# A change to a kernel

A Trainium2 kernel in Tile. Each change is traced through the code before it is run; then its result is given, and at the end why.

## The inputs

From the reference program:

~~~python
kernel_name = 'mk_conv_preact_d4_conv_nchw128_c5f77c'
~~~

The reference program's inputs, by name, type and shape:

~~~text
x: float32 [8, 128, 56, 56]
L0_conv_W_qkv: float32 [128, 384]
L0_conv_b_qkv: float32 [384]
L0_conv_lepe_w: float32 [128, 1, 3, 3]
L0_conv_lepe_b: float32 [128]
L0_conv_W_o: float32 [128, 128]
L0_conv_b_o: float32 [128]
L1_conv_gamma: float32 [128]
L1_conv_beta: float32 [128]
L1_conv_w_in: float32 [256, 128]
L1_conv_b_in: float32 [256]
L1_conv_w_ih: float32 [512, 256]
L1_conv_b_ih: float32 [512]
L1_conv_w_hh: float32 [512, 512]
L1_conv_b_hh: float32 [512]
L1_conv_w_out: float32 [128, 512]
L1_conv_b_out: float32 [128]
L2_conv_w3: float32 [128, 128, 3, 3]
L2_conv_w1: float32 [128, 128]
L2_conv_b: float32 [128, 128]
L3_conv_w1: float32 [128, 128, 3, 3]
L3_conv_w2: float32 [128, 128, 3, 3]
L3_conv_gamma1: float32 [128]
L3_conv_beta1: float32 [128]
L3_conv_mean1: float32 [128]
L3_conv_var1: float32 [128]
L3_conv_gamma2: float32 [128]
L3_conv_beta2: float32 [128]
L3_conv_mean2: float32 [128]
L3_conv_var2: float32 [128]
~~~

## The kernel

This version passes the check below. Parts that the changes do not touch are left out, as marked.

~~~python
import itertools
from contextlib import ExitStack
import numpy as np
import concourse.bass as bass
import concourse.tile as tile
from concourse import mybir
from concourse._compat import with_exitstack
F32 = mybir.dt.float32
I32 = mybir.dt.int32
U32 = mybir.dt.uint32
AF = mybir.ActivationFunctionType
ALU = mybir.AluOpType
AX = mybir.AxisListType
PSUM = bass.MemoryType.PSUM
P = 128
B = 8
HW = 56
NPX = HW * HW
NW = 7
WS = 8
NWIN = NW * NW
WPX = WS * WS
BLK = NW * WPX
NBLK = NPX // BLK
# ... lines 25 to 27 left out
KI, KH = RIN // P, RH // P
PW = HW + 2
EPS = 1e-5
NCH = 17
TC = 186
LEAD = NCH * TC - NPX
WARM = 56
CL = P // 4
VECTORS = (("gamma", 1), ("beta", 1), ("b_in", KI), ("b_ih", KH), ("b_hh", KH), ("b_out", 1))
SEAM = 4e-6
@with_exitstack
def conv_stack_kernel(ctx: ExitStack, tc: tile.TileContext, a: dict, out: bass.AP):
    nc = tc.nc
    const = ctx.enter_context(tc.tile_pool(name="const", bufs=1))
    xpool = ctx.enter_context(tc.tile_pool(name="x", bufs=1))
    small = ctx.enter_context(tc.tile_pool(name="small", bufs=2))
    dram = ctx.enter_context(tc.tile_pool(name="dram", bufs=1, space=bass.MemoryType.DRAM))
    X = xpool.tile([P, B, NPX], F32, name="X")
    xkeep = dram.tile([B, P, NPX], F32, name="xkeep")
    def load_const(name, shape, pool=None):
# ... lines 48 to 50 left out
    def load_x(b, lo, hi, engine):
        cols = slice(lo * BLK, hi * BLK)
        engine.dma_start(X[:, b, cols], a["x"][b][:, cols])
    for lo, hi in ((0, 2), (2, 4), (4, 6), (6, 7)):
# ... lines 55 to 58 left out
    root = const.tile([P, 1], F32, name="root")
# ... lines 60 to 62 left out
    def inv_std(var, n, name):
        sd = small.tile([P, n], F32, name=f"sd_{name}", tag=f"sd{n}")
        nc.scalar.activation(sd, var, AF.Sqrt, bias=eps)
# ... lines 66 to 68 left out
    def channel_stats(b, mv, name):
        st = small.tile([P, NBLK, 6], F32, name=f"st_{name}", tag="st")
        for i in range(NBLK):
            nc.vector.bn_stats(st[:, i, :], X[:, b, i * BLK : (i + 1) * BLK])
        nc.vector.bn_aggr(mv, st.rearrange("p i s -> p (i s)"))
    def group_stats(mean, var, n, psum, tag, name):
        pm = psum.tile([P, n], F32, name=f"pm_{name}", tag=tag)
        nc.tensor.matmul(pm, gavg, mean, start=True, stop=True)
        gm = small.tile([P, n], F32, name=f"gm_{name}", tag=f"gm{n}")
# ... lines 78 to 86 left out
    def group_norm(b, psum, tag, name, mv=None):
        if mv is None:
            mv = small.tile([P, 2], F32, name=f"mv_{name}", tag="mv")
            channel_stats(b, mv, name)
        gm, _, pv = group_stats(mv[:, 0:1], mv[:, 1:2], 1, psum, tag, name)
        _, r = inv_std(pv, 1, name)
        return gm, r
    keep = ctx.enter_context(tc.tile_pool(name="keep", bufs=1))
    broken = keep.tile([1, 1], I32, name="broken")
    held = keep.tile([P, KH * (NCH - 1) * B // 16], F32, name="held")
    between = ExitStack()
    samp = between.enter_context(tc.tile_pool(name="samp", bufs=2))
    with ExitStack() as l0:
# ... lines 100 to 119 left out
        for lo, hi in ((0, 4), (4, 7)):
# ... lines 121 to 140 left out
        qs, ks, selrs, v3s, lepes, os_, st1, norms = {}, {}, {}, {}, {}, {}, {}, {}
        later, tails = [], []
        def fill(pe, end=None, scalar=False):
# ... lines 144 to 154 left out
        def measure(b):
            st = norms[b] = {}
            mv = small.tile([P, 2], F32, name=f"mv0_{b}", tag="mv0", bufs=3)
            stt = small.tile([P, NBLK, 6], F32, name=f"st0_{b}", tag="st0", bufs=3)
            def stats(i):
                nc.vector.bn_stats(stt[:, i, :], X[:, b, i * BLK : (i + 1) * BLK])
                if i == NBLK - 1:
                    nc.vector.bn_aggr(mv, stt.rearrange("p i s -> p (i s)"))
            def mean_mm():
                st["pm"] = psum([P, 1], f"pm0_{b}")
                nc.tensor.matmul(st["pm"], gavg, mv[:, 0:1], start=True, stop=True)
            def mean_end():
                st["gm"] = small.tile([P, 1], F32, name=f"gm0_{b}", tag="gm0", bufs=4)
                nc.vector.tensor_copy(st["gm"], st["pm"])
                d = small.tile([P, 1], F32, name=f"d0_{b}", tag="d0")
                nc.vector.tensor_sub(d, mv[:, 0:1], st["gm"])
                st["e"] = small.tile([P, 1], F32, name=f"e0_{b}", tag="e0")
                nc.vector.tensor_mul(st["e"], d, d)
                nc.vector.tensor_add(st["e"], st["e"], mv[:, 1:2])
            def var_mm():
                st["pv"] = psum([P, 1], f"pv0_{b}")
                nc.tensor.matmul(st["pv"], gavg, st["e"], start=True, stop=True)
            def first_root():
                sd = small.tile([P, 1], F32, name="sd0", tag="sd1")
# ... lines 179 to 181 left out
                st["off"] = small.tile([P, 1], F32, name="off", tag="off", bufs=1)
                nc.vector.tensor_scalar(st["off"], st["gm"], st["r"], -1.0, ALU.mult, ALU.mult)
# ... lines 184 to 197 left out
        def preparation(b):
            st = norms.pop(b)
            xm = samp.tile([P, NWIN], F32, name=f"xm_{b}", tag="xm", bufs=1)
            first = samp.tile([P, NWIN, WPX], F32, name="vp_first", tag="kT") if b == 0 else None
# ... lines 202 to 209 left out
                    nc.vector.tensor_scalar(dst, src, st["gm"], st["r"], ALU.subtract, ALU.mult)
            def sums(i):
                wins = slice(i * NW, (i + 1) * NW)
                nc.vector.tensor_reduce(xm[:, wins], xw[:, wins, :], AX.X, ALU.add)
            def normal(i):
                normalise(i)
                sums(i)
# ... lines 217 to 266 left out
                    nc.tensor.matmul(st["pw"][:, s], wqkv[:, s * P : (s + 1) * P], xm, start=True, stop=True)
# ... lines 268 to 271 left out
                    nc.vector.tensor_scalar(t, st["pw"][:, s], mul, bias, ALU.mult, ALU.add)
# ... lines 273 to 297 left out
        def queries(b, i):
# ... lines 299 to 302 left out
            def end():
# ... lines 304 to 309 left out
        def neighbours(b, i):
            t = strip.tile([3 * CL, 4, (WS + 2) * PW], F32, name=f"v3_{b}_{i}", tag="v3", bufs=1)
            flat = vimg[b % 2].rearrange("(g c) u v -> c g (u v)", c=CL)
# ... lines 313 to 318 left out
        def depthwise(b, i):
            st = {}
            def mm():
                rows = v3s.pop((b, i)).rearrange("p g (u v) -> p g u v", v=PW)
# ... lines 323 to 329 left out
            def end():
# ... lines 331 to 340 left out
        def project(b, i):
            st, cols = {}, slice(i * BLK, (i + 1) * BLK)
            def mm():
                st["py"] = ps_p.tile([P, BLK], F32, name=f"py_{b}_{i}", tag="pp")
# ... lines 345 to 347 left out
            def end():
                nc.vector.scalar_tensor_tensor(X[:, b, cols], st["py"], bo, X[:, b, cols], ALU.add, ALU.add)
                later.append(lambda: nc.gpsimd.dma_start(xkeep[b][:, cols], X[:, b, cols]))
                tails.append(stats)
            def stats():
                if i == 0:
                    st1[b] = small.tile([P, NBLK, 6], F32, name=f"st1_{b}", tag="st1")
                nc.vector.bn_stats(st1[b][:, i, :], X[:, b, cols])
                if i == NW - 1:
                    nc.vector.bn_aggr(mv1[:, b, :], st1[b].rearrange("p i s -> p (i s)"))
# ... lines 358 to 474 left out
        END, FIRST = B * NWIN // 2, -2
        LIGHT, ONE, LONG = range(3)
        MANY = 11
# ... lines 478 to 482 left out
        def job(ready, due, get, scalar=False, size=ONE, name=None, behind=()):
# ... lines 484 to 488 left out
        ET = mybir.EngineType
        order = l0.enter_context(ExitStack())
        order.enter_context(tc.manual_schedule(engines={ET.PE, ET.Activation, ET.DVE, ET.Pool}))
# ... lines 492 to 499 left out
        stats, mean, var = made[measure, 0] = measure(0)
# ... lines 501 to 507 left out
        _, keys, image, pixels, means, route, normalise, sums = made[preparation, 0] = preparation(0)
# ... lines 509 to 527 left out
        def second():
# ... lines 529 to 544 left out
        for b in range(1, B):
            at = [FIRST + 1] * NBLK if b == 1 else [pair_of(b - 2, 0) + i for i in range(NBLK)]
# ... lines 547 to 554 left out
            at = [pair_of(b - 1, i * NW) - 6 for i in range(NBLK)]
            if b == 1:
                at = [max(t, 2 + 2 * i) for i, t in enumerate(at)]
# ... lines 558 to 569 left out
        for p in range(FIRST, END + 6):
# ... lines 571 to 573 left out
            one = next((t for t in ready if not t[4]), None)
            if long:
                one, two = one if len(ready) > MANY else None, long
            else:
                two = next((t for t in ready if t is not one), None)
# ... lines 579 to 630 left out
        for p in range(FIRST, END + 6):
            now, then = 0 <= p < END, 0 <= p + 1 < END
            one, two, light = (t and t[3]() for t in plan[p])
# ... lines 634 to 664 left out
        for _ in range(n):
            nc.tensor.matmul(t, gavg, gavg, start=True, stop=True)
    with ExitStack() as l1:
        c1 = l1.enter_context(tc.tile_pool(name="c1", bufs=1))
        pre = ExitStack()
        ps_1 = pre.enter_context(tc.tile_pool(name="ps_1", bufs=1, space=PSUM))
        whh, wih, win_t, wout = weights
        at = np.cumsum([0] + [n for _, n in VECTORS])
        gamma, beta, bin_, bih, bhh, bout = (vecs[:, lo:hi] for lo, hi in zip(at, at[1:]))
        borders = pre.enter_context(ExitStack())
        borders.enter_context(tc.manual_schedule(engines={mybir.EngineType.PE}))
# ... lines 676 to 684 left out
        gm, d, pv = group_stats(mean, var, B, ps_1, "pa", "l1")
        warm(14, ps_1, "pa")
        sd, r = inv_std(pv, B, "l1")
# ... lines 688 to 700 left out
        vb = c1.tile([P, 1], F32, name="vb1")
# ... lines 702 to 710 left out
        row = fast.enter_context(tc.tile_pool(name="row", bufs=2))
        ps_r = fast.enter_context(tc.tile_pool(name="ps_r", bufs=2, space=PSUM))
        ps_a = fast.enter_context(tc.tile_pool(name="ps_a", bufs=2, space=PSUM))
        def pieces(t):
            c = 0 if t >= LEAD else 1
            at = c * TC + t - LEAD
# ... lines 717 to 720 left out
        tiles = [rest[:, :, lo:hi] for lo, hi in zip(cuts, cuts[1:])]
        tiles.insert(-1, own_[:, : cuts[-2] - LEAD])
        tiles.append(own_[:, cuts[-2] - LEAD :])
        def stats(j):
            nc.vector.bn_stats(st2[:, j, :], tiles[j])
# ... lines 726 to 731 left out
        def prepare(s):
            xn = row.tile([P, 2, NCH, B], F32, name=f"xn_{s}", tag="xn")
            engine = nc.gpsimd if s else nc.vector
            for t in range(2):
                c, src = pieces(pixel(s) + t)
                if c:
                    nc.gpsimd.memset(xn[:, t, :c], 0.0)
                nc.gpsimd.tensor_tensor(
                    xn[:, t, c:], src,
                    ctr.rearrange("p (o b) -> p o b", o=1).broadcast_to((P, NCH - c, B)), ALU.subtract,
                )
                engine.tensor_tensor(
                    xn[:, t, c:], xn[:, t, c:],
                    scl.rearrange("p (o b) -> p o b", o=1).broadcast_to((P, NCH - c, B)), ALU.mult,
                )
            inp = row.tile([P, KI, 2, NCH, B], F32, name=f"inp_{s}", tag="inp")
            for m in range(KI):
                pi = ps_a.tile([P, 2, NCH, B], F32, name=f"pi_{s}_{m}", tag="pi")
                nc.tensor.matmul(pi, win_t[:, m * P : (m + 1) * P], xn, start=True, stop=True)
                th = row.tile([P, 2, NCH, B], F32, name=f"th_{s}_{m}", tag="th")
                nc.scalar.activation(th, pi, AF.Tanh, bias=bine[:, m : m + 1])
                nc.vector.scalar_tensor_tensor(
                    inp[:, m], pi, bine[:, m : m + 1], th, ALU.add, ALU.subtract,
                )
            return inp
# ... lines 757 to 760 left out
        def step(s, x, prev, hs, between=None):
            ps = [ps_r.tile([P, 2, NCH, B], F32, name=f"ps_{s}_{f}", tag=f"ps{f}") for f in range(2)]
            fresh = known(s) is None
# ... lines 764 to 777 left out
            if s < WARM:
                g = row.tile([P, KH, NCH, B], F32, name=f"gk_{s}", tag="gk", bufs=4)
                for m in range(KH):
                    nc.vector.tensor_scalar(g[:, m], ps[m // 2][:, m % 2], bg[:, m : m + 1], None, ALU.add)
# ... lines 782 to 785 left out
            for f in range(2):
                if prev:
                    mm(f, (2, 3), True)
                if fresh:
                    for i in range(2):
                        m = 2 * f + i
                        nc.scalar.activation(hs[f][:, s % 2, i], ps[f][:, i], AF.Tanh, bias=bg[:, m : m + 1])
                else:
                    v = row.tile([P, 2, NCH, B], F32, name=f"v_{s}_{f}", tag=f"v{f}")
                    nc.vector.tensor_tensor(v, ps[f], x[:, 2 * f : 2 * f + 2], ALU.add)
                    nc.scalar.activation(hs[f][:, s % 2], v, AF.Tanh)
        def outputs(s, hs):
            po = ps_a.tile([P, 2, NCH, B], F32, name=f"po_{s}", tag="po")
            def part(ks):
                for k in ks:
                    nc.tensor.matmul(po, wout[:, k, :], hs[k // 2][:, :, k % 2], start=(k == 0), stop=(k == KH - 1))
            def end():
                part((2, 3))
                for t in range(2):
                    c, dst = pieces(pixel(s) + t)
                    nc.vector.scalar_tensor_tensor(dst, po[:, t, c:], bout, dst, ALU.add, ALU.add)
            return [lambda: part((0, 1)), end]
        with tc.manual_schedule(engines={mybir.EngineType.PE}):
            END = WARM + TC
            x, prev, todo = prepare(0), None, []
            done = cuts[1:-1]
            for s in range(0, END, 2):
                hs = [row.tile([P, 2, 2, NCH, B], F32, name=f"hs{f}_{s}", tag=f"hs{f}", bufs=3) for f in range(2)]
                for t in range(2):
                    if known(s) is not None:
                        x = recall(s + t)
                    if todo:
                        todo.pop(0)()
                    step(s + t, x, hs if t else prev, hs)
                    if t == 0 and s + 2 < END and known(s + 2) is None:
                        nxt = prepare(s + 2)
# ... lines 822 to 824 left out
                if done and s >= WARM and pixel(s) > done[0] + 1:
                    stats(len(cuts) - 2 - len(done))
                    if len(done) == 1:
                        stats(len(cuts) - 2)
                    done.pop(0)
                x, prev = nxt, hs
                if s >= WARM:
                    todo = outputs(s, hs)
                if s + 2 == WARM:
                    first = [row.tile([P, 2, 2, NCH, B], F32, name=f"first{f}", tag=f"hs{f}", bufs=3) for f in range(2)]
                    for f in range(2):
                        nc.vector.tensor_copy(first[f][:, 1, :, 1:, :], hs[f][:, 1, :, : NCH - 1, :])
                        nc.gpsimd.memset(first[f][:, 1, :, 0, :], 0.0)
                        nc.gpsimd.tensor_copy(seam[:, 2 * f : 2 * f + 2], hs[f][:, 1, :, : NCH - 1, :])
                    prev = first
# ... lines 840 to 842 left out
            for j in range(len(tiles) - 2, len(tiles)):
                stats(j)
# ... lines 845 to 851 left out
        while part.shape[1] > held.shape[1]:
            half = part.shape[1] // 2
            out_ = part[:, :half] if half > held.shape[1] else held
            nc.gpsimd.tensor_tensor(out_, part[:, :half], part[:, half:], ALU.mult)
            part = out_
        nc.scalar.activation(root, prev[1][:, 1, 1, 0, 0:1], AF.Sqrt, bias=eps, scale=0.0)
        fast.close()
    between.close()
    def convolutions(held=None):
        with ExitStack() as l2:
            c2 = l2.enter_context(tc.tile_pool(name="c2", bufs=1))
            few = l2.enter_context(tc.tile_pool(name="few", bufs=2))
            ps_g = l2.enter_context(tc.tile_pool(name="ps_g", bufs=2, space=PSUM))
            def padded(pool, name, shape):
                p = pool.tile(shape, F32, name=name, tag=name)
                if len(shape) == 3:
                    nc.gpsimd.memset(p[:, 0:PW:PW - 1, :], 0.0)
                    nc.gpsimd.memset(p[:, :, 0:PW:PW - 1], 0.0)
                else:
                    nc.gpsimd.memset(p[:, :, 0:PW:PW - 1, :], 0.0)
                return p
            pad3 = padded(c2, "pad3", [P, PW, PW])
            p2 = ExitStack()
            pool2 = p2.enter_context(tc.tile_pool(name="pool2", bufs=1))
            ps_c = p2.enter_context(tc.tile_pool(name="ps_c", bufs=4, space=PSUM))
            pads = [pad3, padded(pool2, "pad2", [P, PW, PW])]
            g3 = pool2.tile([3 * CL, 4, PW * PW], F32, name="g3")
# ... lines 879 to 883 left out
            nc.sync.dma_start(m1, a["m1"])
            bmat = pool2.tile([P, P], F32, name="bmat")
            nc.sync.dma_start(bmat, a["L2_conv_b"])
            bsum = few.tile([P, 1], F32, name="bsum")
            bnv = few.tile([P, 2, 4], F32, name="bnv")
            for k in range(2):
                for v, n in enumerate(("gamma", "beta", "mean", "var")):
                    nc.sync.dma_start(
                        bnv[:, k, v : v + 1], a[f"L3_conv_{n}{k + 1}"].rearrange("(p o) -> p o", o=1)
                    )
            bns = few.tile([P, 2, 2], F32, name="bns")
            bn = [(bns[:, k, 0:1], bns[:, k, 1:2]) for k in range(2)]
            rows3 = g3.rearrange("p r (u v) -> p r u v", v=PW)
            CH = (0, 10, 18, 34, 50, PW)
            class Norm:
                def __init__(self, b, name, st=None):
                    self.b, self.name = b, name
                    self.mv = few.tile([P, 2], F32, name=f"mv_{name}", tag="mv2", bufs=3)
                    self.st = few.tile([P, NBLK, 6], F32, name=f"st_{name}", tag="st2") if st is None else st
                    self.known = st is not None
                def stats(self, i):
                    if not self.known:
                        nc.vector.bn_stats(self.st[:, i, :], X[:, self.b, i * BLK : (i + 1) * BLK])
                    if i == NBLK - 1:
                        nc.vector.bn_aggr(self.mv, self.st.rearrange("p i s -> p (i s)"))
                def mean_mm(self):
                    self.pm = ps_g.tile([P, 1], F32, name=f"pm_{self.name}", tag="pg")
                    nc.tensor.matmul(self.pm, gavg, self.mv[:, 0:1], start=True, stop=True)
                def mean_end(self):
                    self.gm = few.tile([P, 1], F32, name=f"gm_{self.name}", tag="gm2")
                    nc.vector.tensor_copy(self.gm, self.pm)
                    self.e = few.tile([P, 1], F32, name=f"e_{self.name}", tag="e2")
                    nc.vector.tensor_sub(self.e, self.mv[:, 0:1], self.gm)
                    nc.vector.tensor_mul(self.e, self.e, self.e)
                    nc.vector.tensor_add(self.e, self.e, self.mv[:, 1:2])
                def var_mm(self):
                    self.pv = ps_g.tile([P, 1], F32, name=f"pv_{self.name}", tag="pg")
                    nc.tensor.matmul(self.pv, gavg, self.e, start=True, stop=True)
# ... lines 922 to 931 stand in the diff
                        X[:, self.b, (lo - 1) * HW : (hi - 1) * HW].rearrange("p (u v) -> p u v", v=HW),
                        self.gm, self.r, ALU.subtract, ALU.mult,
                    )
            def spread(b, c):
                flat = pads[b % 2].rearrange("p u v -> p (u v)")
                lo, hi = CH[c] * PW, CH[c + 1] * PW
                for r in range(4):
                    for k in range(3):
                        n = hi - lo - k
                        dst = g3[k * CL : (k + 1) * CL, r, lo : lo + n]
                        src = flat[r * CL : (r + 1) * CL, lo + k : lo + k + n]
                        if r == k:
                            nc.scalar.copy(dst, src)
                        else:
                            (nc.sync, nc.gpsimd)[(r + k) % 2].dma_start(dst, src)
            pcs = {}
            def within(n):
                i = n % NBLK
                pcs[n] = ps_c.tile([P, WS, HW], F32, name=f"pc2_{n}", tag="pc")
                for dy in range(3):
                    for r in range(4):
                        nc.tensor.matmul(
                            pcs[n][r * CL : (r + 1) * CL], w3[:, dy, r, :],
                            rows3[:, r, i * WS + dy : i * WS + dy + WS, :HW], start=(dy == 0), stop=False,
                        )
            def between(n):
                b, i = divmod(n, NBLK)
                nc.tensor.matmul(
                    pcs[n], w1, pads[b % 2][:, 1 + i * WS : 1 + (i + 1) * WS, 1 : 1 + HW], start=False, stop=True
                )
            def add(n):
                b, i = divmod(n, NBLK)
                cols = slice(i * BLK, (i + 1) * BLK)
                nc.vector.scalar_tensor_tensor(
                    X[:, b, cols], pcs.pop(n).rearrange("p u v -> p (u v)"), bsum, X[:, b, cols], ALU.add, ALU.add
                )
# ... lines 968 to 983 stand in the diff
                    ga, be, me, va = (bnv[:, k, v : v + 1] for v in range(4))
                    sd = few.tile([P, 1], F32, name=f"sdb{k}", tag="sdb")
                    nc.scalar.activation(sd, va, AF.Sqrt, bias=eps)
                    nc.vector.reciprocal(sc, sd)
                    nc.vector.tensor_mul(sc, sc, ga)
                    nc.vector.tensor_mul(sh, me, sc)
                    nc.vector.tensor_sub(sh, be, sh)
            def judge():
                ones = few.tile([P, 1], F32, name="ones")
                worst = few.tile([P, 1], F32, name="worst")
                def gather():
                    nc.vector.memset(ones, 1.0)
                    nc.vector.tensor_reduce(worst, held, AX.X, ALU.min)
                def count():
                    pn = ps_g.tile([1, 1], F32, name="pn", tag="pg")
                    nc.tensor.matmul(pn, worst, ones, start=True, stop=True)
                    nc.vector.tensor_scalar(broken, pn, P - 0.5, None, ALU.is_lt)
                return gather, count
            ET = mybir.EngineType
            weights, verdict = [], None
            norms = [Norm(0, "l2_0", known if held is not None else None), Norm(1, "l2_1")]
            with ExitStack() as order:
                if held is not None:
                    order.enter_context(tc.manual_schedule(engines={ET.PE, ET.Activation, ET.DVE, ET.Pool}))
                for i in range(NBLK):
                    norms[0].stats(i)
                warm(8, ps_g, "pg")
                norms[0].mean_mm()
                norms[0].mean_end()
                norms[0].var_mm()
                warm(26, ps_g, "pg")
                norms[1].stats(0)
                norms[0].root()
                for c in range(5):
                    norms[0].normal([c])
                    spread(0, c)
                nc.vector.tensor_mul(w1, w1, m1)
                nc.vector.tensor_reduce(bsum, bmat, AX.X, ALU.add)
                for i in range(1, NBLK):
                    norms[1].stats(i)
                for n in range(B * NBLK):
                    b, i = divmod(n, NBLK)
                    if i == 0 and b + 2 <= B:
                        norms.append(Norm((b + 2) % B, f"l2_{b + 2}"))
                    then = norms[b + 1]
                    within(n)
                    if i == 1:
                        then.mean_mm()
                        then.mean_end()
                    if i == 2:
                        then.var_mm()
                        then.root()
                    if n % 2:
                        between(n - 1)
                        between(n)
                        add(n - 1)
                        add(n)
                    if i == 3:
                        then.normal([0, 1])
                        then.normal([2])
                        then.normal([3, 4])
                    if b + 1 < B:
                        for c in {3: (0, 1), 4: (2,), 6: (3, 4)}.get(i, ()):
                            spread(b + 1, c)
                    if b + 2 <= B:
                        norms[b + 2].stats(i)
                    if held is not None and b == 1 and i in (3, 5):
                        verdict = verdict or judge()
                        verdict[i == 5]()
                    if (b, i) == (1, 4):
                        batch_norms()
                    if i == 0 and b in (1, 3):
                        weights.append(transformed(f"w{(b + 1) // 2}c_t"))
                    if 1 <= b <= 4 and i >= 3:
                        for f in weights[-1][1][i - 3 + 4 * ((b - 1) % 2) :][:1]:
                            f()
            (ua, _), (ub, _) = weights
# ... lines 1061 to 1145 stand in the diff
    with tc.If(flag > 0):
        for b in range(B):
            nc.sync.dma_start(X[:, b, :], xkeep[b])
        with ExitStack() as l1:
            c1 = l1.enter_context(tc.tile_pool(name="c1b", bufs=1))
            sequential_rnn(tc, a, X, c1, *rnn_weights(nc, c1, a), bine, bg, bout, ctr, scl)
        convolutions()
def rnn_weights(nc, pool, a):
    win_t = pool.tile([P, RIN], F32, name="win_t")
    nc.sync.dma_start(win_t, a["w_in_t"])
    wih = pool.tile([P, KI, RH], F32, name="wih")
    nc.sync.dma_start(wih, a["w_ih_t"].rearrange("(k p) h -> p k h", p=P))
    whh = pool.tile([P, KH, RH], F32, name="whh")
    nc.sync.dma_start(whh, a["w_hh_t"].rearrange("(k p) h -> p k h", p=P))
    wout = pool.tile([P, KH, P], F32, name="wout")
    nc.sync.dma_start(wout, a["w_out_t"].rearrange("(k p) o -> p k o", p=P))
    return win_t, wih, whh, wout
def sequential_rnn(tc, a, X, c1, win_t, wih, whh, wout, bine, bg, bout, ctr, scl):
    nc = tc.nc
    with ExitStack() as st:
        seq = st.enter_context(tc.tile_pool(name="seq", bufs=1))
        row = st.enter_context(tc.tile_pool(name="seqrow", bufs=2))
        ps_r = st.enter_context(tc.tile_pool(name="sps_r", bufs=1, space=PSUM))
        ps_h = st.enter_context(tc.tile_pool(name="sps_h", bufs=1, space=PSUM))
        ps_a = st.enter_context(tc.tile_pool(name="sps_a", bufs=2, space=PSUM))
        _sequential_rnn(tc, a, X, seq, row, ps_r, ps_h, ps_a, win_t, wih, whh, wout, bine, bg, bout, ctr, scl)
def _sequential_rnn(tc, a, X, c1, row, ps_r, ps_h, ps_a, win_t, wih, whh, wout, bine, bg, bout, ctr, scl):
    nc = tc.nc
    xg = [c1.tile([P, HW, KH, B], F32, name=f"xg{i}", tag=f"xg{i}") for i in range(2)]
    hs = [
        [c1.tile([P, HW, 2, 32], F32, name=f"hs{i}{f}", tag=f"hs{i}{f}") for f in range(2)]
        for i in range(2)
    ]
    for h in hs[0] + hs[1]:
        nc.gpsimd.memset(h, 0.0)
    hsum = c1.tile([P, B], F32, name="hsum")
    nc.sync.dma_start(hsum, a["hsum"])
    RB = HW * B
    uid = itertools.count()
    def gate_inputs(off, dst):
        u = next(uid)
        state = {}
        def norm():
            xn = row.tile([P, HW, B], F32, name=f"xn_{u}", tag="xn")
            view = xn.rearrange("p t b -> p b t")
            nc.gpsimd.tensor_tensor(
                view, X[:, :, bass.ds(off, HW)],
                ctr.rearrange("p (b o) -> p b o", o=1).broadcast_to((P, B, HW)), ALU.subtract,
            )
            nc.gpsimd.tensor_tensor(
                xn, xn, scl.rearrange("p (o b) -> p o b", o=1).broadcast_to((P, HW, B)), ALU.mult
            )
            state["xn"] = xn.rearrange("p t b -> p (t b)")
            state["inp"] = row.tile([P, KI, RB], F32, name=f"inp_{u}", tag="inp")
        def shrink(m):
            pi = ps_a.tile([P, RB], F32, name=f"pi_{u}_{m}", tag="pa")
            nc.tensor.matmul(pi, win_t[:, m * P : (m + 1) * P], state["xn"], start=True, stop=True)
            th = row.tile([P, RB], F32, name=f"th_{u}_{m}", tag="th")
            nc.scalar.activation(th, pi, AF.Tanh, bias=bine[:, m : m + 1])
            nc.vector.scalar_tensor_tensor(
                state["inp"][:, m, :], pi, bine[:, m : m + 1], th, ALU.add, ALU.subtract
            )
        def gate_mm(m, k):
            if k == 0:
                state[m] = ps_a.tile([P, HW, B], F32, name=f"pg_{u}_{m}", tag="pa")
# ... lines 1211 to 1215 left out
            if k == KI - 1:
                nc.scalar.activation(dst[:, :, m, :], state[m], AF.Identity, bias=bg[:, m : m + 1])
        steps = [norm] + [lambda m=m: shrink(m) for m in range(KI)]
        steps += [lambda m=m, k=k: gate_mm(m, k) for m in range(KH) for k in range(KI)]
        return steps
    def outputs(off, h):
        u = next(uid)
        state = {}
        def mm(k):
            if k == 0:
                state["po"] = ps_a.tile([P, HW, B], F32, name=f"po_{u}", tag="pa")
            nc.tensor.matmul(state["po"], wout[:, k, :], h[k // 2][:, :, k % 2, :B], start=(k == 0), stop=(k == KH - 1))
            if k == KH - 1:
                xr = X[:, :, bass.ds(off, HW)]
                nc.vector.scalar_tensor_tensor(
                    xr, state["po"].rearrange("p t b -> p b t"), bout, xr, ALU.add, ALU.add
                )
        return [lambda k=k: mm(k) for k in range(KH)]
    def recur(i, between):
        u = next(uid)
        todo = list(between)
        every = HW / max(1, len(todo))
        for t in range(HW):
            src, at = (hs[i], t - 1) if t else (hs[1 - i], HW - 1)
            pa = [ps_r.tile([P, RH // 2], F32, name=f"pa_{u}_{t}_{f}", tag=f"pa{f}") for f in range(2)]
            for f in range(2):
                for k in range(KH):
                    nc.tensor.matmul(
                        pa[f][32 * k : 32 * k + 32, :], src[k // 2][:, at, k % 2, :],
# ... lines 1245 to 1255 left out
            while todo and (len(between) - len(todo)) * every <= t:
                todo.pop(0)()
        for step in todo:
            step()
    def row_pair(off, last):
        recur(0, gate_inputs(off + HW, xg[1]))
        recur(1, outputs(off, hs[0]) + ([] if last else gate_inputs(off + 2 * HW, xg[0])))
        for step in outputs(off + HW, hs[1]):
# ... lines 1264 to 1266 left out
    npair = HW // 2
    with tc.For_i(0, npair - 1, 1) as i:
        row_pair(i * (2 * HW), False)
    row_pair((npair - 1) * 2 * HW, True)
ORDER = np.arange(P).reshape(CL, 4).T.reshape(P)
def _layouts(inputs):
    g = {k: np.asarray(v) for k, v in inputs.items()}
    ch = np.arange(P)
    one = np.float32
    same = ORDER[:, None] % 4 == ORDER[None, :] % 4
    conv = lambda w: w[ORDER][:, ORDER].transpose(1, 2, 3, 0).reshape(P, 9, P)
    w3 = conv(g["L2_conv_w3"]).reshape(4, CL, 3, 3, 4, CL)
    lepe = np.zeros((3, CL, 3, 4, CL), one)
# ... lines 1280 to 1282 left out
    a = {
# ... lines 1284 to 1293 left out
        "ident": np.eye(P, dtype=one),
        "gavg": (ORDER[:, None] // 4 == ORDER[None, :] // 4).astype(one) / one(4),
        "hmask": (ch[:, None] // 16 % 2 == np.arange(2)[None, :]).astype(one),
        "own": (ch[:, None] // 64 == ch[None, :] // 16 % 2).astype(one),
        "hsum": (ch[:, None] % 32 == np.arange(B)[None, :]).astype(one),
        "m1": (~same).astype(one),
# ... lines 1300 to 1314 left out
def kernel(**inputs):
# ... lines 1316 to 1319 left out
    for name, v in _layouts(inputs).items():
        arrays[f"in_{name}_dram"] = v
        aps[name] = nc.dram_tensor(f"in_{name}_dram", v.shape, mybir.dt.from_np(v.dtype), kind="ExternalInput").ap()
# ... lines 1323 to 1328 left out
~~~

## The check

Each version is built for the chip and then run in the instruction-level simulator with its race detector on. The run must end, and the outputs must be finite and agree with the reference within bounds. A version can fail by a data race, a semaphore race, a deadlock, NaN or inf, wrong values, a read of memory that it has not written, or a refusal by the build. The simulator fills memory that was never written with NaN and refuses most reads of bytes that still belong to an earlier tile. Tile gives a tile its slot at its first write; tiles of one tag take their slots in the order in which the code first writes them, while other ready work may be reordered; a deadlock over slots is found when the kernel is built.

## Change 1, to the kernel above

~~~diff
--- before.py
+++ after.py
@@ -922,10 +922,12 @@
                 def root(self):
                     self.sd = few.tile([P, 1], F32, name=f"sd_{self.name}", tag="sd2")
                     nc.scalar.activation(self.sd, self.pv, AF.Sqrt, bias=eps)
+                def invert(self):
+                    self.r = few.tile([P, 1], F32, name=f"r_{self.name}", tag="r2")
+                    nc.vector.reciprocal(self.r, self.sd)
                 def normal(self, cs):
                     if cs[0] == 0:
-                        self.r = few.tile([P, 1], F32, name=f"r_{self.name}", tag="r2")
-                        nc.vector.reciprocal(self.r, self.sd)
+                        self.invert()
                     lo, hi = max(CH[cs[0]], 1), min(CH[cs[-1] + 1], PW - 1)
                     nc.vector.tensor_scalar(
                         pads[self.b % 2][:, lo:hi, 1 : 1 + HW],
@@ -968,16 +970,23 @@
             def transformed(name):
                 w = pool2.tile([P, 9, P], F32, name=f"t_{name}", tag="t")
                 nc.sync.dma_start(w, a[name])
-                u = c2.tile([P, 3, 4, P], F32, name=f"u_{name}", tag=f"u_{name}")
-                g = w.rearrange("p (y x) o -> p y x o", x=3)
-                one, two = u[:, :, 1, :], u[:, :, 2, :]
+                u = c2.tile([P, 3, 6, P], F32, name=f"u_{name}", tag=f"u_{name}")
+                g = w.rearrange("p (y x) o -> p x y o", x=3)
+                at = u.rearrange("p y k o -> p k y o")
+                dve = nc.vector
+                def first():
+                    dve.tensor_scalar(at[:, 0], g[:, 0], 0.25, None, ALU.mult)
+                    dve.tensor_copy(at[:, 5], g[:, 2])
                 return u, [
-                    lambda: nc.vector.tensor_copy(u[:, :, 0, :], g[:, :, 0, :]),
-                    lambda: nc.vector.tensor_copy(u[:, :, 3, :], g[:, :, 2, :]),
-                    lambda: nc.vector.tensor_add(two, g[:, :, 0, :], g[:, :, 2, :]),
-                    lambda: nc.vector.tensor_add(one, two, g[:, :, 1, :]),
-                    lambda: nc.vector.tensor_sub(two, two, g[:, :, 1, :]),
-                    lambda: nc.vector.tensor_scalar(u[:, :, 1:3, :], u[:, :, 1:3, :], 0.5, None, ALU.mult),
+                    first,
+                    lambda: dve.tensor_add(at[:, 2], g[:, 0], g[:, 2]),
+                    lambda: dve.tensor_add(at[:, 1], at[:, 2], g[:, 1]),
+                    lambda: dve.tensor_sub(at[:, 2], at[:, 2], g[:, 1]),
+                    lambda: dve.scalar_tensor_tensor(at[:, 4], g[:, 2], 4.0, g[:, 0], ALU.mult, ALU.add),
+                    lambda: dve.scalar_tensor_tensor(at[:, 3], g[:, 1], 2.0, at[:, 4], ALU.mult, ALU.add),
+                    lambda: dve.scalar_tensor_tensor(at[:, 4], g[:, 1], -2.0, at[:, 4], ALU.mult, ALU.add),
+                    lambda: (dve.tensor_scalar(at[:, 1:3], at[:, 1:3], -1.0 / 6, None, ALU.mult),
+                             dve.tensor_scalar(at[:, 3:5], at[:, 3:5], 1.0 / 24, None, ALU.mult)),
                 ]
             def batch_norms():
                 for k, (sc, sh) in enumerate(bn):
@@ -1061,85 +1070,153 @@
             p2.close()
             c3 = l2.enter_context(tc.tile_pool(name="c3", bufs=1))
             blk = l2.enter_context(tc.tile_pool(name="blk", bufs=2))
-            ps_w = l2.enter_context(tc.tile_pool(name="ps_w", bufs=3, space=PSUM))
-            H2 = HW // 2
-            va = padded(c3, "va", [P, 4, PW, H2])
-            vb = padded(c3, "vb", [P, 4, PW, H2])
+            ps_w = l2.enter_context(tc.tile_pool(name="ps_w", bufs=2, space=PSUM))
+            RB, H4 = 14, HW // 4
+            NB = HW // RB
+            CUT = (1, 2 + RB, 2 + 2 * RB, 2 + 3 * RB, PW - 1)
+            va = padded(c3, "va", [P, 6, PW, H4])
+            vb = padded(c3, "vb", [P, 6, PW, H4])
             edges = []
             for i in range(2):
-                e = c3.tile([P, WS, PW], F32, name=f"edge{i}", tag=f"edge{i}")
+                e = c3.tile([P, RB, PW], F32, name=f"edge{i}", tag=f"edge{i}")
                 nc.gpsimd.memset(e[:, :, 0:PW:PW - 1], 0.0)
                 edges.append(e)
-            def column_sums(v, rows, img):
-                d = [img[:, :, k : k + 2 * H2 - 1 : 2] for k in range(4)]
-                nc.gpsimd.tensor_tensor(v[:, 0, rows, :], d[0], d[2], ALU.subtract)
-                nc.vector.tensor_tensor(v[:, 1, rows, :], d[1], d[2], ALU.add)
-                nc.vector.tensor_tensor(v[:, 2, rows, :], d[2], d[1], ALU.subtract)
-                nc.gpsimd.tensor_tensor(v[:, 3, rows, :], d[1], d[3], ALU.subtract)
-            def conv3(u, v, i, name):
-                pc = ps_w.tile([P, 4, 256], F32, name=name, tag="pw")
-                m = [pc[:, k, : WS * H2].rearrange("p (y x) -> p y x", x=H2) for k in range(4)]
-                for k in (1, 2, 0, 3):
+            def column_sums(v, lo, img, name, quick=False):
+                n = img.shape[1]
+                rows = slice(lo, lo + n)
+                low, high = (img[:, :, k : k + HW].rearrange("p r (t k) -> p k r t", k=4) for k in (0, 2))
+                ab, ce, fg = (
+                    blk.tile([P, 2, RB + 1, H4], F32, name=f"{k}_{name}", tag=k, bufs=1 + (k == "ce"))[:, :, :n]
+                    for k in ("ab", "ce", "fg")
+                )
+                other = nc.vector if quick else nc.gpsimd
+                def differences():
+                    for k in range(2):
+                        nc.vector.scalar_tensor_tensor(
+                            ab[:, k], low[:, 1 + k], -4.0, high[:, 1 + k], ALU.mult, ALU.add
+                        )
+                    other.tensor_tensor(ce, high[:, 1:3], low[:, 1:3], ALU.subtract)
+                    nc.gpsimd.tensor_tensor(fg, low[:, 0:4:3], high[:, 0:4:3], ALU.subtract)
+                    other.tensor_tensor(v[:, 1, rows], ab[:, 1], ab[:, 0], ALU.add)
+                    other.tensor_tensor(v[:, 2, rows], ab[:, 1], ab[:, 0], ALU.subtract)
+                def ends():
+                    for k, m in ((3, 2.0), (4, -2.0)):
+                        nc.vector.scalar_tensor_tensor(v[:, k, rows], ce[:, 0], m, ce[:, 1], ALU.mult, ALU.add)
+                    nc.vector.scalar_tensor_tensor(v[:, 0, rows], fg[:, 0], 4.0, ce[:, 1], ALU.mult, ALU.add)
+                    nc.vector.scalar_tensor_tensor(v[:, 5, rows], ce[:, 0], -4.0, fg[:, 1], ALU.mult, ALU.subtract)
+                return differences, ends
+            def products(u, v, i, name):
+                pc = ps_w.tile([P, 3, 2, 256], F32, name=name, tag="pw")
+                for k, (bank, half) in ((1, (0, 0)), (3, (0, 1)), (2, (1, 0)), (4, (1, 1)), (0, (2, 0)), (5, (2, 1))):
                     for dy in range(3):
                         nc.tensor.matmul(
-                            m[k], u[:, dy, k, :], v[:, k, i * WS + dy : i * WS + dy + WS, :],
-                            start=(dy == 0), stop=(dy == 2),
+                            pc[:, bank, half, : RB * H4].rearrange("p (y x) -> p y x", x=H4), u[:, dy, k, :],
+                            v[:, k, i * RB + dy : i * RB + dy + RB, :], start=(dy == 0), stop=(dy == 2),
                         )
-                c = blk.tile([P, WS, H2], F32, name=f"c_{name}", tag="c")
-                nc.scalar.copy(c, m[1])
-                t = blk.tile([P, 2, WS, H2], F32, name=f"t_{name}", tag="t")
-                nc.vector.tensor_tensor(t[:, 0], c, m[2], ALU.add)
-                nc.vector.tensor_tensor(t[:, 1], c, m[2], ALU.subtract)
-                y = blk.tile([P, WS, H2, 2], F32, name=f"y_{name}", tag="yy")
-                nc.vector.tensor_tensor(y[:, :, :, 0], t[:, 0], m[0], ALU.add)
-                nc.vector.tensor_tensor(y[:, :, :, 1], t[:, 1], m[3], ALU.subtract)
+                return pc
+            def outputs(pc, name):
+                shape = [P, 2, RB * H4]
+                m = [pc[:, k, :, : RB * H4] for k in range(3)]
+                c, c2_, s, d, w = (
+                    blk.tile(shape, F32, name=f"{k}_{name}", tag=k, bufs=2 - (k == "cc"))
+                    for k in ("c", "cc", "s", "d", "w")
+                )
+                nc.scalar.copy(c, m[0])
+                nc.scalar.copy(c2_, m[1])
+                nc.vector.tensor_tensor(s, c, m[1], ALU.add)
+                nc.gpsimd.tensor_tensor(d, c, c2_, ALU.subtract)
+                nc.gpsimd.tensor_tensor(w[:, 0], s[:, 0], s[:, 1], ALU.add)
+                y = blk.tile([P, RB, H4, 4], F32, name=f"y_{name}", tag="y", bufs=3)
+                at = y.rearrange("p y x o -> p o (y x)")
+                nc.vector.scalar_tensor_tensor(at[:, 2], s[:, 1], 4.0, s[:, 0], ALU.mult, ALU.add)
+                nc.vector.scalar_tensor_tensor(at[:, 1], d[:, 1], 2.0, d[:, 0], ALU.mult, ALU.add)
+                nc.vector.scalar_tensor_tensor(w[:, 1], d[:, 1], 8.0, d[:, 0], ALU.mult, ALU.add)
+                nc.vector.tensor_tensor(at[:, 0:4:3], w, m[2], ALU.add)
                 return y.rearrange("p y x o -> p y (x o)")
-            def shift(b, gm, r):
-                sh = small.tile([P, 1], F32, name=f"sh_{b}", tag="sh")
-                nc.vector.tensor_mul(sh, gm, r)
-                nc.vector.tensor_sub(sh, bn[1][1], sh)
-                return dict(r=r, sh=sh)
-            def prepare(b):
-                end = {}
-                mv = small.tile([P, 2], F32, name=f"mv3_{b}", tag="mv")
-                def norm():
-                    gm, r = group_norm(b, ps_g, "pg", f"l3_{b}", mv)
-                    nc.vector.tensor_scalar(
-                        pad3[:, 1 : 1 + HW, 1 : 1 + HW], X[:, b, :].rearrange("p (u v) -> p u v", v=HW),
-                        gm, r, ALU.subtract, ALU.mult,
-                    )
-                    end.update(shift(b, gm, r))
-                half = HW // 2
-                sums = lambda y: column_sums(va, slice(1 + y, 1 + y + half), pad3[:, 1 + y : 1 + y + half, :])
-                stats = lambda: channel_stats(b, mv, f"l3_{b}")
-                return end, [stats, norm, lambda: sums(0), lambda: sums(half)]
-            def layer3(b, end):
-                then, steps = prepare(b + 1) if b + 1 < B else (None, [])
-                for i in range(NBLK):
-                    y = conv3(ua, va, i, f"pc3a_{b}_{i}")
-                    mid = edges[(b * NBLK + i) % len(edges)]
+            def shift(norm):
+                off = few.tile([P, 1], F32, name=f"off_{norm.name}", tag="off")
+                nc.vector.tensor_scalar(off, norm.gm, norm.r, -1.0, ALU.mult, ALU.mult)
+                sh = few.tile([P, 1], F32, name=f"sh_{norm.name}", tag="sh")
+                nc.vector.tensor_add(sh, bn[1][1], off)
+                norm.off, norm.sh = off, sh
+            def normal(norm, k):
+                lo, hi = CUT[k], CUT[k + 1]
+                nc.scalar.activation(
+                    pad3[:, lo:hi, 1 : 1 + HW],
+                    X[:, norm.b, (lo - 1) * HW : (hi - 1) * HW].rearrange("p (u v) -> p u v", v=HW),
+                    AF.Identity, bias=norm.off, scale=norm.r,
+                )
+            waiting = []
+            def settle():
+                for f in waiting:
+                    f()
+                waiting.clear()
+            def into_va(name, k, quick=False):
+                return column_sums(va, CUT[k], pad3[:, CUT[k] : CUT[k + 1], :], f"{name}_{k}", quick)
+            def layer3(b, norm, begin):
+                then = Norm(b + 1, f"l3_{b + 1}") if b + 1 < B else None
+                for i in range(NB):
+                    name = f"pc3a_{b}_{i}"
+                    pc = products(ua, va, i, name)
+                    if then and i == 2:
+                        then.mean_mm()
+                    if then and i == 3:
+                        then.var_mm()
+                    if i in begin:
+                        settle()
+                        begin[i]()
+                    y = outputs(pc, name)
+                    mid = edges[i % 2]
                     nc.scalar.activation(mid[:, :, 1 : 1 + HW], y, AF.Relu, bias=bn[0][1], scale=bn[0][0])
-                    column_sums(vb, slice(1 + i * WS, 1 + (i + 1) * WS), mid)
-                    if i == NBLK - 2 and steps:
-                        steps.pop(0)()
-                for i in range(NBLK):
-                    cols = slice(i * BLK, (i + 1) * BLK)
-                    y = conv3(ub, vb, i, f"pc3b_{b}_{i}")
-                    u = blk.tile([P, WS, HW], F32, name=f"u_{b}_{i}", tag="u")
-                    nc.scalar.activation(u, y, AF.Identity, bias=end["sh"], scale=bn[1][0])
-                    u = u.rearrange("p u v -> p (u v)")
-                    nc.vector.scalar_tensor_tensor(u, X[:, b, cols], end["r"], u, ALU.mult, ALU.add)
-                    y = blk.tile([P, BLK], F32, name=f"y_{b}_{i}", tag="y")
-                    nc.vector.scalar_tensor_tensor(y, u, 0.0, X[:, b, cols], ALU.max, ALU.add)
-                    nc.sync.dma_start(out[b][:, cols], y)
-                    if steps:
-                        steps.pop(0)()
+                    settle()
+                    first, second = column_sums(vb, 1 + i * RB, mid, name)
+                    if then and i == 0:
+                        for k in range(4):
+                            then.stats(k)
+                    first()
+                    waiting.append(second)
+                    if then and i == 1:
+                        for k in range(4, NBLK):
+                            then.stats(k)
+                    if then and i == 2:
+                        then.mean_end()
+                    if then and i == 3:
+                        then.root()
+                        then.invert()
+                        shift(then)
+                        normal(then, 0)
+                        normal(then, 1)
+                for i in range(NB):
+                    name = f"pc3b_{b}_{i}"
+                    pc = products(ub, vb, i, name)
+                    y = outputs(pc, name)
+                    nc.scalar.activation(y, y, AF.Identity, bias=norm.sh, scale=bn[1][0])
+                    settle()
+                    if then:
+                        first, second = into_va(f"va_{b}", i)
+                        first()
+                        waiting.append(second)
+                        if i < 2:
+                            normal(then, i + 2)
+                    flat, cols = y.rearrange("p u v -> p (u v)"), slice(i * RB * HW, (i + 1) * RB * HW)
+                    def residual(flat=flat, cols=cols):
+                        nc.vector.scalar_tensor_tensor(flat, X[:, b, cols], norm.r, flat, ALU.mult, ALU.add)
+                        nc.vector.scalar_tensor_tensor(flat, flat, 0.0, X[:, b, cols], ALU.max, ALU.add)
+                        nc.sync.dma_start(out[b][:, cols], flat)
+                    waiting.insert(0, residual)
                 return then
-            for lo, hi in ((1, 11), (11, 27), (27, 43), (43, 57)):
-                column_sums(va, slice(lo, hi), pad3[:, lo:hi, :])
-            end = shift(0, norms[B].gm, norms[B].r)
-            for b in range(B):
-                end = layer3(b, end)
+            with ExitStack() as order:
+                if held is not None:
+                    order.enter_context(tc.manual_schedule(engines={ET.PE, ET.Activation, ET.DVE, ET.Pool}))
+                norm = norms[B]
+                for k in range(2):
+                    for f in into_va("begin", k, True):
+                        f()
+                shift(norm)
+                begin = {k - 2: lambda k=k: [f() for f in into_va("begin", k)] for k in (2, 3)}
+                for b in range(B):
+                    norm = layer3(b, norm, {} if b else begin)
+                settle()
     convolutions(held)
     flag = nc.values_load(broken[0:1, 0:1], min_val=0, max_val=1,
                           skip_runtime_bounds_check_because="the result of a comparison")
~~~

### Trace

1. Hunks in the diff's order.
- `Norm.invert` is split out of `normal` (pool `few`, tag `r2`).
- `transformed` builds `u` as `[P, 3, 6, P]` in eight steps instead of `[P, 3, 4, P]` in six (pools `c2`, `pool2`).
- Layer 3: `ps_w` gets 2 buffers of `[P, 3, 2, 256]`. `va`/`vb` become `[P, 6, 58, 14]` and the edges `[P, 14, 58]`. New `blk` tags are `ab`, `ce`, `fg`, `c`, `cc`, `s`, `d`, `w`, `y`; new `few` tags are `off`, `sh`.
- `layer3` runs four blocks of 14 rows, defers work through `waiting`, and holds four engines to a manual order when `held` is given.

2. Does `normal` still set `r` before using it? With `cs[0] == 0`, `self.invert()` runs first, on the `sd` from `root`. For `norms[8]`, `normal([0, 1])` at b=7, i=3 sets `r` before `shift(norm)` reads it.

3. Are all weight steps taken? `weights[-1][1][i - 3 + 4 * ((b - 1) % 2) :][:1]` takes 0..3 at b=1, i=3..6, and 4..7 at b=2. The list has eight entries. The second weight follows at b=3, 4.
Values: plane 0 = g0/4, 5 = g2, 1 and 2 = -(g0 ± g1 + g2)/6. Plane 4 is first 4·g2+g0; plane 3 adds 2·g1 to it, then 4 subtracts 2·g1; both are scaled by 1/24. Plane 4 is read for plane 3 before it is overwritten. These are the weights for four outputs per tile.

4. Input sums. `low` holds d0..d3 and `high` d2..d5; the last index is 2+55 = 57, inside 58. ab = (d3-4d1, d4-4d2), ce = (d3-d1, d4-d2), fg = (d0-d2, d3-d5).
v0 = 4d0-5d2+d4; v1 and v2 = ab1 ± ab0; v3 and v4 = ±2·ce0+ce1; v5 = -4·ce0-fg1 = 4d1-5d3+d5. All six match the transform paired with step 3.

5. Outputs. The bank/half list gives m[0]=(m1,m3), m[1]=(m2,m4), m[2]=(m0,m5). So s=(m1+m2, m3+m4) and d=(m1-m2, m3-m4).
y2=s0+4s1, y1=d0+2d1, y0=s0+s1+m0, y3=d0+8d1+m5. Correct. `at` merges y and x since 14·4 = 56 is the row stride.

6. PSUM. One `pc` is 3·2·256·4 = 6144 bytes, exactly three banks. Two make six, plus two for `ps_g`: eight, with `ps_c` gone at `p2.close()`. Each output has 196 columns in a 256-column half.
Does the second group in a bank spoil the first? The Trainium skill's PSUM page says a starting matmul clears bits, not data, over the bank. k=1 ends its three `dy` before k=3 starts, so nothing is left to accumulate.
ScalarE's `c2_` and VectorE's `s` both read bank 1, but Tile's bank tracker orders two engines on one bank. `s` and the final add each have one PSUM input. GpSimd reads only `c`, `c2_`, `s`, SBUF tiles.

7. Row coverage, since a deferred writer traced after its reader would leave old bytes.
`CUT` = (1, 16, 30, 44, 57): 15, 14, 14 and 13 rows fit RB+1 = 15. Image 0: the first two pieces fill rows 1..29. Product 0 reads 0..15 and product 1 reads 14..29. `begin[0]` fills 30..43 in trip 0, before product 2 (28..43). `begin[1]` fills 44..56 in trip 1, before product 3 (42..57). Rows 0 and 57 come from `padded`.
For `vb`, block i writes rows 1+14i..14+14i. When the second loop begins, only block 3's `second` is pending (rows 43..56). Product 0 reads up to 15, then `settle()` runs before product 1. For the next image's `va`, piece 3's `second` (44..56) settles in trip 0 of the next `layer3`, before product 3. This holds for a middle image alike.

8. `pad3`: `normal(then, 0)` and `normal(then, 1)` run in the first loop's trip 3, pieces 2 and 3 in the second loop's trips 0 and 1, and `into_va` takes piece i in trip i. Each piece is written before its read. Image 0's readers of `pad3` end in trip 1. Border columns stay zero. `bias=norm.off` is -gm·r, so the activation equals (x-gm)·r.

9. Statistics: rows 0..3 of `stats` run at i=0, 4..6 with the aggregate at i=1, `mean_mm` and `mean_end` at i=2, `var_mm` and `root` at i=3, each after its source. X is no longer changed in layer 3.

10. Can slots deadlock in the manual order? `fg` has one buffer and its reader is the deferred `ends`; every new `first()` follows a `settle()`, and `begin[i]` is preceded by `settle()`. `ab` and `cc` have all readers traced before the next write. `y` with three buffers has its `residual` settled one trip later. `r` for image b is last read in the settle of trip 0 in the next `layer3`, while the third `r2` comes at that loop's trip 3. `off` and `sh` likewise. No wait points forward.

11. Residual: `flat = X·r + (scale·y + sh)`, with `sh` = BN shift - gm·r, then max 0 plus X, then the DMA from the same `flat`. The default arguments bind `flat` and `cols`; `norm` stays this image's. The last `settle()` empties the list.

12. Space in the layer-3 phase, 32-byte rounding. X 100352, `pad3` 13472, two `u` 18432, `va`+`vb` 38976, edges 6528, four of `ab/ce/fg` 6784, nine of 1568 = 14112, `y` 9408: 208064. `few` adds about 1248 and `keep` 288 (KH = 4), giving 209600.
The skill's SBUF page gives about 208 KiB usable, leaving about 3200 for `const` and `small`. Visible parts of those: `gavg` 512, vectors, `root` and other columns a few hundred, `st0` 576, `st1` 384, and many 64-byte tags. That is roughly 2.5 to 3.3 KB, but parts are in left-out lines, so the total cannot be closed. The layer-2 phase is near 207 KB before the same small pools.

13. Weighing. The algebra, rows, banks and slots close. The riskiest new access is product 3 reading `va` rows whose `ends` are deferred; `settle()` in trip 0 closes it. What remains is the narrow SBUF margin of step 12, and, less, the larger rounding of this transform. The forecast is a pass, with a refusal for space as the alternative.

Verdict before the run: it passes the check (chance of passing: 74 in 100).

### Result

The version passed the check. It also gave the right result on a Trainium2 chip.

## Why change 1 passed

A near version deadlocked:

~~~text
DeadlockException: Deadlock detected!
Tile fg_begin_3_43138 (needed by I-43142, InstTensorTensor from kernel.py::1099) is waiting for a slot of tag 'fg' of pool 'blk' (bufs=1); all of that tag's slots are held by fg_pc3a_0_0_43106.
If the tiles on a line above must be live at the same time, raise bufs= for their tag or give some of them another tag.
  line 1400, in kernel: with tile.TileContext(nc) as tc:
~~~

From that version to this one:

~~~diff
--- before.py
+++ after.py
@@ -1163,6 +1163,7 @@
                     if then and i == 3:
                         then.var_mm()
-                    for f in begin.get(i, ()):
-                        f()
+                    if i in begin:
+                        settle()
+                        begin[i]()
                     y = outputs(pc, name)
                     mid = edges[i % 2]
@@ -1213,5 +1214,5 @@
                         f()
                 shift(norm)
-                begin = {k - 2: [lambda k=k: [f() for f in into_va("begin", k)]] for k in (2, 3)}
+                begin = {k - 2: lambda k=k: [f() for f in into_va("begin", k)] for k in (2, 3)}
                 for b in range(B):
                     norm = layer3(b, norm, {} if b else begin)
~~~

The place most easily broken is tag `fg`, which gets `bufs=1 + (k == "ce")`, so one slot. Its tile is written in `differences` and last read in `ends`, which is deferred by `waiting.append(second)`.

In trip 0 of image 0's first loop, `first()` writes `fg_pc3a_0_0` and its `ends` stays in `waiting`. In trip 1, `begin[1]` writes `fg_begin_3` before the trip's later `settle()`.

The passing version puts `settle()` directly before `begin[i]()`, so the deferred reads come earlier in the program and free the slot.

The near version runs `for f in begin.get(i, ()): f()` with no settle. Its message names exactly this pair: `fg_begin_3_43138` waits for a slot held by `fg_pc3a_0_0_43106`. The reads that would release it come later in the order that `tc.manual_schedule` fixes, so neither can advance.

The deciding rule is that a one-slot tag's last reader must not stand, in an engine's fixed order, behind work that needs the tag's next tile. The code gives the slot count and order, and the message confirms the wait. In trip 0 `waiting` is empty, so that `settle()` changes nothing. Tag `ce` has two slots; the message names only `fg`.

The trace in hindsight. The forecast was right. Step 10 decided it: `fg` has one buffer, its reader is the deferred `ends`, and "`begin[i]` is preceded by `settle()`". That is the pair the near version's message names. One detail of step 1 is false and changes nothing: `c` and `y` are not new `blk` tags, since the earlier kernel already used both with other shapes. 

Recounted: 6144 bytes per `pc`, `CUT` = (1, 16, 30, 44, 57), 208064 bytes of large tiles, 209600 with `few` and `keep`, about 3200 left.

The space part of step 12 rested on left-out lines for `const`, `small` and some layer-2 tiles; the build's acceptance settles that the kernel fits. The check settles the rounding doubt of step 13 within its bounds, and the chip run gave the right result.

To carry over. When a change defers the last reader of a one-slot tag under a manual order, list every place that writes that tag next, including one-off start-up work, and check that the deferred reader is issued before each.
